# A change to a kernel

A Trainium2 kernel in raw Bass for eight cores. Each change is traced through the code before it is run; then its result is given, and at the end why.

## The reference

~~~python
import numpy as np
import jax
import jax.numpy as jnp
def _softmax(x, axis=-1):
    return jax.nn.softmax(x, axis=axis)
def _gelu(x):
    return jax.nn.gelu(x, approximate=True)
def _silu(x):
    return jax.nn.silu(x)
def _sigmoid(x):
    return jax.nn.sigmoid(x)
def _layernorm(x, axis=-1, eps=1e-5):
    m = jnp.mean(x, axis=axis, keepdims=True)
    v = jnp.var(x, axis=axis, keepdims=True)
    return (x - m) / jnp.sqrt(v + eps)
def _scatter_add(tgt, idx, src, axis=0):
    return tgt.at[idx].add(src)
def _segment_sum(src, seg, n):
    return jax.ops.segment_sum(src, seg, n)
kernel_name = 'mk_seq_preln_d1_jaxref_2048_50e964'
def setup_inputs(seed: int = 0):
    np.random.seed(seed)
    _w = jnp.asarray
    def _L0_attn_setup():
        import jax, jax.numpy as jnp
        import numpy as np
        EPS = 1e-06
        def rms_norm(x, weight):
            xf = x.astype(jnp.float32)
            normed = xf * jax.lax.rsqrt(jnp.mean(xf * xf, axis=-1, keepdims=True) + EPS)
            return normed.astype(x.dtype) * weight
        B, S, E = (2, 4096, 2048)
        H, D, M = (16, 128, 1024)
        key = jax.random.key(seed)
        ks = jax.random.split(key, 8)
        std = 0.02
        return {'query_input': jax.random.normal(ks[0], (B, S, E), dtype=jnp.float32), 'W_in': jax.random.normal(ks[1], (H * D, E), dtype=jnp.float32) * std, 'W_q': jax.random.normal(ks[2], (D, D), dtype=jnp.float32) * std, 'W_k': jax.random.normal(ks[3], (D, D), dtype=jnp.float32) * std, 'W_v': jax.random.normal(ks[4], (D, D), dtype=jnp.float32) * std, 'stored_patterns': jax.random.normal(ks[5], (H, M, D), dtype=jnp.float32) * std, 'norm_query_w': jnp.ones((E,), dtype=jnp.float32), 'norm_retrieved_w': jnp.ones((H * D,), dtype=jnp.float32), 'beta': jnp.asarray(1.0, dtype=jnp.float32)}
    _L0_attn_in = _L0_attn_setup()
    def _L0_ffn_setup():
        import jax, jax.numpy as jnp
        import numpy as np
        HIDDEN = 2048
        INTER = 8192
        B, S = (4, 1024)
        def _qmatmul(x, w_int8, scale):
            y = jnp.einsum('bsh,ho->bso', x, w_int8.astype(x.dtype))
            return y * scale
        key = jax.random.key(seed)
        ks = jax.random.split(key, 7)
        x = jax.random.normal(ks[0], (B, S, HIDDEN), dtype=jnp.float32)
        w_gate = jax.random.randint(ks[1], (HIDDEN, INTER), -128, 128, dtype=jnp.int32).astype(jnp.int8)
        w_up = jax.random.randint(ks[2], (HIDDEN, INTER), -128, 128, dtype=jnp.int32).astype(jnp.int8)
        w_down = jax.random.randint(ks[3], (INTER, HIDDEN), -128, 128, dtype=jnp.int32).astype(jnp.int8)
        s_gate = jax.random.uniform(ks[4], (INTER,), dtype=jnp.float32) * 0.02 + 0.001
        s_up = jax.random.uniform(ks[5], (INTER,), dtype=jnp.float32) * 0.02 + 0.001
        s_down = jax.random.uniform(ks[6], (HIDDEN,), dtype=jnp.float32) * 0.02 + 0.001
        return {'x': x, 'w_gate': w_gate, 'w_up': w_up, 'w_down': w_down, 's_gate': s_gate, 's_up': s_up, 's_down': s_down}
    _L0_ffn_in = _L0_ffn_setup()
    _d = {
        "L0_attn_query_input": _L0_attn_in["query_input"],
        "L0_attn_W_in": _L0_attn_in["W_in"],
        "L0_attn_W_q": _L0_attn_in["W_q"],
        "L0_attn_W_k": _L0_attn_in["W_k"],
        "L0_attn_W_v": _L0_attn_in["W_v"],
        "L0_attn_stored_patterns": _L0_attn_in["stored_patterns"],
        "L0_attn_norm_query_w": _L0_attn_in["norm_query_w"],
        "L0_attn_norm_retrieved_w": _L0_attn_in["norm_retrieved_w"],
        "L0_attn_beta": _L0_attn_in["beta"],
        "L0_ffn_w_gate": _L0_ffn_in["w_gate"],
        "L0_ffn_w_up": _L0_ffn_in["w_up"],
        "L0_ffn_w_down": _L0_ffn_in["w_down"],
        "L0_ffn_s_gate": _L0_ffn_in["s_gate"],
        "L0_ffn_s_up": _L0_ffn_in["s_up"],
        "L0_ffn_s_down": _L0_ffn_in["s_down"],
    }
    _x0 = _d["L0_attn_query_input"]
    _d["L0_attn_query_input"] = jax.random.normal(jax.random.fold_in(jax.random.key(seed), 1), (2, 4096, 2048), dtype=_x0.dtype)
    del _x0
    return _d
def reference(L0_attn_query_input, L0_attn_W_in, L0_attn_W_q, L0_attn_W_k, L0_attn_W_v, L0_attn_stored_patterns, L0_attn_norm_query_w, L0_attn_norm_retrieved_w, L0_attn_beta, L0_ffn_w_gate, L0_ffn_w_up, L0_ffn_w_down, L0_ffn_s_gate, L0_ffn_s_up, L0_ffn_s_down):
    def _L0_attn_ref(query_input, W_in, W_q, W_k, W_v, stored_patterns, norm_query_w, norm_retrieved_w, beta):
        import jax, jax.numpy as jnp
        import numpy as np
        EPS = 1e-06
        def rms_norm(x, weight):
            xf = x.astype(jnp.float32)
            normed = xf * jax.lax.rsqrt(jnp.mean(xf * xf, axis=-1, keepdims=True) + EPS)
            return normed.astype(x.dtype) * weight
        B, S, E = query_input.shape
        H, M, D = stored_patterns.shape
        normed_q = rms_norm(query_input, norm_query_w)
        proj = normed_q @ W_in.T
        q = proj.reshape(B, S, H, D) @ W_q.T
        k = stored_patterns @ W_k.T
        v = stored_patterns @ W_v.T
        b = jax.nn.sigmoid(beta)
        scores = jnp.einsum('bshd,hmd->bhsm', q * b, k)
        probs = jax.nn.softmax(scores, axis=-1)
        attn_out = jnp.einsum('bhsm,hmd->bshd', probs, v)
        attn_flat = attn_out.reshape(B, S, H * D)
        retrieved = rms_norm(attn_flat, norm_retrieved_w)
        return retrieved + query_input
    def _L0_ffn_ref(x, w_gate, w_up, w_down, s_gate, s_up, s_down):
        import jax, jax.numpy as jnp
        import numpy as np
        HIDDEN = 2048
        INTER = 8192
        B, S = (4, 1024)
        def _qmatmul(x, w_int8, scale):
            y = jnp.einsum('bsh,ho->bso', x, w_int8.astype(x.dtype))
            return y * scale
        gate = jax.nn.silu(_qmatmul(x, w_gate, s_gate))
        up = _qmatmul(x, w_up, s_up)
        fuse = gate * up
        return _qmatmul(fuse, w_down, s_down)
    x = L0_attn_query_input
    x = x + _L0_attn_ref(_layernorm(x, axis=-1), L0_attn_W_in, L0_attn_W_q, L0_attn_W_k, L0_attn_W_v, L0_attn_stored_patterns, L0_attn_norm_query_w, L0_attn_norm_retrieved_w, L0_attn_beta)
    x = x + _L0_ffn_ref(_layernorm(x, axis=-1), L0_ffn_w_gate, L0_ffn_w_up, L0_ffn_w_down, L0_ffn_s_gate, L0_ffn_s_up, L0_ffn_s_down)
    return x
~~~

## The kernel

This version passes the check below. Parts that the changes do not touch are left out, as marked.

~~~python
# ... lines 1 to 5 stand in the diff
from concourse.bass_utils import run_bass_kernel_spmd
F32 = mybir.dt.float32
BF16 = mybir.dt.bfloat16
I8 = mybir.dt.int8
I32 = mybir.dt.int32
U8 = mybir.dt.uint8
AF = mybir.ActivationFunctionType
ALU = mybir.AluOpType
NCORE = 8
T = 1024
NT = 8
HT = 512
E = 2048
EC = 16
H = 16
D = 128
M = 1024
MC = 8
II = 8192
IC = 64
NQ = 4
EPS_LN = 1e-5
EPS_RMS = 1e-6
# ... lines 29 to 34 left out
O_NS = 117248
O_PAT = 125440
O_FUSE = 0
O_SG = 131072
O_NQT = 133632
O_X = 166400
O_T3 = 182784
# ... lines 42 to 50 stand in the diff
        self.n = 0
        self.ops = []
        self.seen = {}
    def wait(self, *toks):
        for tok in toks:
            if tok is None:
                continue
            sem, val = tok
            if self.seen.get(id(sem), 0) >= val:
                continue
            self.seen[id(sem)] = val
            self.ops.append(lambda En, s=sem, v=val: En.wait_ge(s, v))
    def do(self, fn, *toks):
        self.wait(*toks)
        self.ops.append(fn)
    def tick(self, fn, *toks):
        self.wait(*toks)
        self.n += 1
        self.ops.append(lambda En, fn=fn, s=self.sem: fn(En).then_inc(s, 1))
        return (self.sem, self.n)
class Slot:
    def __init__(self, sem):
        self.sem = sem
        self.n = 0
    def dma(self, lane, dst, src, *toks):
        lane.wait(*toks)
        self.n += 16
        lane.ops.append(lambda En, d=dst, s=src, h=self.sem: En.dma_start(out=d, in_=s).then_inc(h, 16))
        return (self.sem, self.n)
def _build_nc():
    nc = bass.Bass("TRN2", target_bir_lowering=False)
    def din(name, shape, dt):
# ... lines 83 to 102 stand in the diff
    with ctx:
        def sb(name, cols, dt):
            return ctx.enter_context(nc.sbuf_tensor(name, [128, cols], dt))
# ... lines 106 to 120 stand in the diff
        mv1 = sb("mv1_s", NT * 2, F32)
        u1 = sb("u1_s", NT * 2, F32)
        r1 = sb("r1_s", NT * 2, F32)
        c1 = sb("c1_s", NT * 4, F32)
        ssq = sb("ssq_s", 2 * NT, F32)
        ssm = sb("ssm_s", NT, F32)
        rq = sb("rq_s", NT, F32)
        mv2 = sb("mv2_s", NT * 2, F32)
        r2 = sb("r2_s", NT, F32)
        n2 = sb("n2_s", NT, F32)
        nwa = sb("nwa_s", 8, F32)
        nwb = sb("nwb_s", 8, F32)
        nwi = sb("nwi_s", 8, I32)
# ... lines 134 to 138 left out
        PSb = PS.bitcast(BF16)
        def sem(name):
            return ctx.enter_context(nc.semaphore(name))
        pe = Lane(sem("pe"))
        act = Lane(sem("act"))
# ... lines 144 to 153 stand in the diff
        s_wr = Slot(sem("dwr"))
        s_spill = [Slot(sem("dsp%d" % i)) for i in range(NT)]
        s_wd = [Slot(sem("dwd%d" % i)) for i in range(8)]
        s_sd = Slot(sem("dsd"))
        s_xg = [Slot(sem("dxg%d" % i)) for i in range(3)]
        s_xr = [Slot(sem("dxr%d" % i)) for i in range(4)]
        s_out = [Slot(sem("dout%d" % i)) for i in range(4)]
        def bank(b, n=512, at=0):
            return PS[:, b * 512 + at: b * 512 + at + n]
        bank_free = [[] for _ in range(8)]
        xb = [fv(O_X, 2048), fv(O_X + 8192, 2048), fv(O_A + 16384, 2048), fv(O_A + 24576, 2048)]
        xg = [fv(O_X, 2048), fv(O_X + 8192, 2048), fv(O_PAT, 2048)]
        ns = [bv(O_NS, 2048), bv(O_NS + 4096, 2048)]
# ... lines 167 to 171 left out
        pj = [bv(O_PJ + i * 1024, 512) for i in range(2)]
        A = bv(O_A, NT * E)
        A3 = A.rearrange("p (j c) -> p j c", c=E)
        nqT = [bv(O_NQT + hf * 16384, 8192).rearrange("p (ec t) -> p ec t", t=HT) for hf in range(2)]
        x1T = nqT
# ... lines 177 to 190 stand in the diff
            slots += [(0, h), (1, h)]
        slots += [(1, h) for h in range(A_ONLY)]
        NS = len(slots)
        w_heads = []
        w_index = []
        for hf, h in slots:
            if not w_heads or w_heads[-1] != h:
                w_heads.append(h)
            w_index.append(len(w_heads) - 1)
        e_heads = []
        for hf, h in slots:
            if h not in e_heads:
                e_heads.append(h)
        t_w = {}
        w_done = {}
        t_pat = {}
        pat_done = {}
        def load_w(n):
            if n < len(w_heads) and n not in t_w:
                t_w[n] = s_w[n % 4].dma(pool, wb[n % 4], win_d[w_heads[n]], w_done.get(n - 4))
# ... lines 211 to 216 stand in the diff
        load_pat(1)
# ... lines 218 to 237 stand in the diff
            for i in range(i0, i1):
                t = dve.tick(lambda En, i=i: En.bn_stats(st[:, i * 6:(i + 1) * 6],
                                                         xt[:, i * 512:(i + 1) * 512]))
            if i1 == 4:
                t = dve.tick(lambda En: En.bn_aggr(mv, st), t)
            return t
        t_c1 = [None] * NT
        t_nqs = [None] * NT
        nsfree = [None, None]
        t_nqT = [[], []]
        def ln_in(j, i0=0, i1=4):
            u, mv = u1[:, 2 * j:2 * j + 2], mv1[:, 2 * j:2 * j + 2]
            t = moments(xb[j % 4], j % 4, mv, i0, i1, t_x[j])
            if i1 < 4:
                return None
            dve.do(lambda En: En.tensor_scalar(u[:, 0:1], mv[:, 1:2], EPS_LN, None, ALU.add), t)
            return dve.tick(lambda En: En.tensor_scalar(u[:, 1:2], mv[:, 1:2], 1.0 + EPS_RMS,
                                                        EPS_RMS * EPS_LN, ALU.mult, ALU.add), t)
        def ln_cols(j, t):
            mv, r, c = mv1[:, 2 * j:2 * j + 2], r1[:, 2 * j:2 * j + 2], c1[:, 4 * j:4 * j + 4]
            t_nb = dve.tick(lambda En: En.tensor_scalar(c[:, 0:1], mv[:, 0:1], r[:, 1:2], -1.0,
                                                        ALU.mult, ALU.mult), t)
            dve.do(lambda En: En.tensor_scalar(c[:, 1:2], mv[:, 0:1], r[:, 0:1], -1.0, ALU.mult, ALU.mult))
            t_c1[j] = dve.tick(lambda En: En.tensor_scalar(c[:, 2:3], r[:, 0:1], 1.0, None, ALU.add))
            return t_nb
        def ln_apply(j, t_nb):
            r, c = r1[:, 2 * j:2 * j + 2], c1[:, 4 * j:4 * j + 4]
            t_nqs[j] = act.tick(lambda En: En.activation(ns[j % 2], xb[j % 4], AF.Identity, bias=c[:, 0:1],
                                                         scale=r[:, 1:2]), t_nb, t_x[j], nsfree[j % 2])
        def transposed(b, src, k0, n, *toks):
            pb = PSb[:, b * 1024: b * 1024 + n * 128]
# ... lines 269 to 289 stand in the diff
                    t = act.tick(lambda En, i=i: En.activation(nqT[hf][:, k0 + i, o:o + 128], pb[:, i, :], AF.Identity,
                                                               scale=nqw[:, k0 + i:k0 + i + 1]))
            bank_free[b] = [t]
            t_nqT[hf].append(t)
        def first_rows():
            t_s = [None] * 4
            for j in range(4):
                u, r = u1[:, 2 * j:2 * j + 2], r1[:, 2 * j:2 * j + 2]
                t = ln_in(j)
                t = dve.tick(lambda En, u=u: En.reciprocal(u, u), t)
                t_s[j] = act.tick(lambda En, u=u, r=r: En.sqrt(r, u), t)
                if j >= 1:
                    nqT_part(j - 1, 0, 8, 2 * ((j - 1) % 2))
                t_nb = ln_cols(j, t_s[j])
                ln_apply(j, t_nb)
# ... lines 305 to 311 stand in the diff
                if j == 2:
                    kv(0, 0, act, 4)
                    kv(0, 1, act, 5)
            nqT_part(3, 0, 8, 2)
            nqT_part(3, 8, 8, 3, act)
            kv(0, 2, dve, 6)
            kv(0, 3, dve, 7)
        def second_rows():
            jobs = {}
            def at(s, p, f):
                jobs.setdefault((s, p), []).append(f)
            tk = {}
# ... lines 324 to 356 stand in the diff
        t_v = {}
        def kv(n, c, eng, b=7):
            h = e_heads[n]
            pat = patb[n % 2]
            pe.wait(t_pat[n], tg[0], *bank_free[b])
            if c < 2:
                t = pe.tick(lambda En: En.matmul(bank(b), gm[:], pat[:, c * 512:(c + 1) * 512],
                                                 start=True, stop=True))
                dst = kT[:, h * M + c * 512: h * M + (c + 1) * 512]
                src = bank(b)
            else:
# ... lines 368 to 374 stand in the diff
                        t = pe.tick(f)
                g = h * MC + (c - 2) * 4
                dst = v3[:, g:g + 4, 0:D]
                src = bank(b).rearrange("p (g d) -> p g d", d=D)
            if c == 3:
                pat_done[n] = t
                load_pat(n + 2)
            if eng is act:
                t = act.tick(lambda En: En.activation(dst, src, AF.Copy), t)
            else:
                t = dve.tick(lambda En: En.tensor_copy(dst, src), t)
            bank_free[b] = [t]
            (t_kT if c < 2 else t_v).setdefault(h, []).append(t)
        t_pj = {}
        def proj(s, k0, k1):
            hf, h = slots[s]
            n = w_index[s]
            if k0 == 0:
                pe.wait(t_w[n], *t_nqT[hf], *bank_free[6])
            w = wb[n % 4]
            for ec in range(k0, k1):
                f = lambda En, ec=ec: En.matmul(bank(6), w[:, ec * 128:(ec + 1) * 128], nqT[hf][:, ec, :],
                                                start=(ec == 0), stop=(ec == EC - 1))
                if ec < EC - 1:
                    pe.do(f)
            if k1 == EC:
                t = pe.tick(f)
                if s + 1 == NS or w_index[s + 1] != n:
                    w_done[n] = t
                    load_w(n + 4)
                t_pj[s] = dve.tick(lambda En: En.tensor_copy(pj[s % 2], bank(6)), t)
                bank_free[6] = [t_pj[s]]
        t_exp = {}
        def scores(s, p):
            hf, h = slots[s]
            b = 2 * (p % 2)
            pe.wait(t_pj[s], t_kT[h][p // 2], *bank_free[b], *bank_free[b + 1])
# ... lines 412 to 423 left out
        t_A = [None, None]
        def values(s, j):
            hf, h = slots[s]
            b = 4 + j // 2
            o = (j % 2) * 132
            if j % 2 == 0:
                pe.wait(*bank_free[b])
            pe.wait(t_exp[s], *t_v[h], t_ones)
# ... lines 432 to 439 left out
            if j % 2 == 1:
                u3 = bank(b, 264).rearrange("p (j c) -> p j c", c=132)
                j0 = hf * 4 + j - 1
# ... lines 443 to 445 left out
                t = dve.tick(lambda En: En.tensor_tensor(A3[:, j0:j0 + 2, h * 128:(h + 1) * 128], u3[:, :, 0:128],
                                                         r.unsqueeze(2).to_broadcast([128, 2, 128]), ALU.mult),
                             t, *(t_nqs if hf else t_nqs[:4]))
                bank_free[b] = [t]
                t_A[hf] = t
        t_spill = [None] * NT
        t_x1T = [[], []]
        t_x1n = [None] * NT
        def load_x(j, *toks):
            t_x[j] = s_xg[j % 3].dma(sp, xg[j % 3], x_d[j], *toks)
        def squares(j, c, *toks):
            n = 1024
            t = act.tick(lambda En: En.activation(ns[j % 2][:, 0:n], A3[:, j, c * n:(c + 1) * n], AF.Square,
                                                  accum_out=ssq[:, 2 * j + c:2 * j + c + 1]), nsfree[j % 2], *toks)
            nsfree[j % 2] = t
            t_ssq[(j, c)] = t
        t_ssq = {}
        def x1T_part(hf, j, k0, b):
            pb, t = transposed(b, ns[j % 2], k0, 8, t_x1n[j])
            if k0 == 8:
                nsfree[j % 2] = t
            o = (j % 4) * 128
            t = dve.tick(lambda En: En.tensor_copy(x1T[hf][:, k0:k0 + 8, o:o + 128], pb), t)
            bank_free[b] = [t]
            t_x1T[hf].append(t)
# ... lines 471 to 557 stand in the diff
            for p in range(4):
                scores(s, p)
                if s + 1 < NS and p < 2:
                    proj(s + 1, 8 * p, 8 * p + 8)
                if nxt is not None:
                    kv(nxt, p, act if p % 2 else dve)
                if s > 0:
# ... lines 565 to 574 stand in the diff
        NI = len(items)
        t_wg = {}
        up_done = {}
        t_fuse = [None] * IC
        sgs = [bv(O_ET, 1024), bv(O_ET + 2048, 1024), bv(O_T3, 1024), bv(O_SG, 1024)]
        sg_free = [None] * 4
        def load_gu(i):
            if i >= NI:
                return
            ic = items[i][0]
# ... lines 585 to 590 left out
            t_wg[i] = (s_w[a].dma(pool, wb[a], wg_d[ic], *f0), s_w[b].dma(pool, wb[b], wu_d[ic], *f0))
        load_gu(0)
        load_gu(1)
        def item(i, late=None):
            ic, hfs = items[i]
# ... lines 596 to 602 left out
            wg, wu = wb[(2 * i) % 4], wb[(2 * i) % 4 + 1]
            for k, (b0, w) in enumerate(((bg, wg), (bu, wu))):
                pe.wait(t_wg[i][k])
                for n, hf in enumerate(hfs):
                    pe.wait(*bank_free[b0 + n], *t_x1T[hf])
                    for hc in range(EC):
                        f = lambda En, n=n, hf=hf, hc=hc, b0=b0, w=w: En.matmul(
                            bank(b0 + n), w[:, hc * 128:(hc + 1) * 128], x1T[hf][:, hc, :],
                            start=(hc == 0), stop=(hc == EC - 1))
                        if n == nh - 1 and hc == EC - 1:
# ... lines 613 to 615 left out
                if k == 0:
                    t_g = t
                    if late is not None:
                        late()
                else:
                    t_u = t
            up_done[i] = t_u
            load_gu(i + 2)
# ... lines 624 to 633 stand in the diff
                bank_free[bu + n] = [t]
            t_fuse[ic] = t
        pv_done = [None]
        def tail_values():
            for j in range(4):
                values(NS - 1, j)
            pv_done[0] = (pe.sem, pe.n)
        for i in range(NI):
            if i == 0:
# ... lines 643 to 654 stand in the diff
        ob = [fv(O_X + 12288, 512), fv(O_X + 14336, 512), fv(O_NQT + 28672, 512), fv(O_NQT + 30720, 512)]
        h_end = up_done[NI - 1]
        g_end = t_x1n[5:] + t_spill[5:]
        t_sd = s_sd.dma(sp, sdt, sd_d, t_gend)
        NG = NQ * 16
        t_wd = {}
        wd_done = {}
        def load_wd(g):
            if g < NG and g not in t_wd:
                toks = [wd_done.get(g - 8)]
                if g < 8:
                    toks += g_end if g < 3 else [h_end]
                t_wd[g] = s_wd[g % 8].dma(pool, wdb[g % 8], wd_d[g // 16, g % 16], *toks)
# ... lines 668 to 675 left out
        def load_xr(k):
            if k < len(pairs):
                q, j = pairs[k]
                t_xr[k] = s_xr[k % 4].dma(act, xr[k % 4], x1sp_d[j][:, q * 512:(q + 1) * 512],
                                          t_spill[j], ep.get(k - 4), h_end)
        for k in range(4):
            load_xr(k)
        def epilogue(k, t):
            q, j = pairs[k]
            o = ob[k % 4]
            t = dve.tick(lambda En: En.tensor_tensor(o, bank(j), sdt[:, q * 512:(q + 1) * 512], ALU.mult),
# ... lines 687 to 693 left out
        def down(q, g, j, c):
            ic = g * 4 + c
# ... lines 696 to 698 left out
        for q in range(NQ):
            for g in range(14):
                pe.wait(t_wd[q * 16 + g], *[t_fuse[g * 4 + c] for c in range(4)])
                for j in jorder:
                    if g == 0:
                        pe.wait(*bank_free[j])
# ... lines 705 to 710 left out
            pe.wait(t_wd[q * 16 + 14], t_wd[q * 16 + 15], *t_fuse[56:])
# ... lines 712 to 723 left out
        for k in range(len(pairs) - 4, len(pairs)):
            sp.wait(t_out[k])
        blk = ctx.enter_context(nc.Block())
        blk.tensor(lambda En: [f(En) for f in pe.ops])
        blk.scalar(lambda En: [f(En) for f in act.ops])
        blk.vector(lambda En: [f(En) for f in dve.ops])
        blk.sync(lambda En: [f(En) for f in sp.ops])
        blk.gpsimd(lambda En: [f(En) for f in pool.ops])
    return nc
_NC_CACHE = [None]
def _get_nc():
    if _NC_CACHE[0] is None:
        _NC_CACHE[0] = _build_nc()
    return _NC_CACHE[0]
def _prepare(L0_attn_query_input, L0_attn_W_in, L0_attn_W_q, L0_attn_W_k, L0_attn_W_v,
             L0_attn_stored_patterns, L0_attn_norm_query_w, L0_attn_norm_retrieved_w,
             L0_attn_beta, L0_ffn_w_gate, L0_ffn_w_up, L0_ffn_w_down, L0_ffn_s_gate,
             L0_ffn_s_up, L0_ffn_s_down):
    def f32(a):
        return np.asarray(a, dtype=np.float32)
    x = np.ascontiguousarray(f32(L0_attn_query_input))
# ... lines 745 to 769 stand in the diff
        in_maps.append(dict(shared, x=xs))
    return in_maps, (B, S, E_)
def kernel(**inputs):
    in_maps, (B, S, E_) = _prepare(**inputs)
    nc = _get_nc()
    res = run_bass_kernel_spmd(nc, in_maps, core_ids=list(range(NCORE)))
    outs = [np.asarray(res.results[c]["out"], dtype=np.float32).reshape(T, E_) for c in range(NCORE)]
    return np.concatenate(outs, axis=0).reshape(B, S, E_)
~~~

## The check

Each version is built for the chip and then run in the instruction-level simulator with its race detector on. The run must end, and the outputs must be finite and agree with the reference within bounds. A version can fail by a data race, a semaphore race, a deadlock, NaN or inf, wrong values, a read of memory that it has not written, or a refusal by the build. The simulator fills memory that was never written with NaN and refuses most reads of bytes that still belong to an earlier tile. The race detector takes semaphore waits and drains, with what follows from them, as order. Queue order serves between TensorE's matmuls and transposes, except in the row-tile case below; on another engine it does not order a compute instruction's write after an earlier compute instruction's read, whatever the distance. It also counts as data races, when nothing orders them, two engines on one PSUM bank and 32-partition quadrant, reads included; two matmuls from different row tiles of one tiling mode into one bank and quadrant; and two Pool instructions in which different Q7 cores both read or both write the same 16 partitions, the cores being counted from each operand's start partition. A wait on an engine's compute instruction covers its earlier compute instructions. Most reads of SBUF or PSUM bytes last written under another tensor's name are refused, padding included.

## Change 1, to the kernel above

~~~diff
--- before.py
+++ after.py
@@ -1,5 +1,4 @@
 import numpy as np
-import ml_dtypes
 from contextlib import ExitStack
 import concourse.bass as bass
 import concourse.mybir as mybir
@@ -42,9 +41,8 @@
 O_WR = 184832
 O_W = 193024
 ARENA = 209408
-A_ONLY = 8
-B_START = 2
-N_HALF = 10
+A_ONLY = 10
+N_HALF = 14
 class Lane:
     def __init__(self, sem):
         self.sem = sem
@@ -83,20 +81,14 @@
         return nc.dram_tensor(name, shape, dt, kind="ExternalInput").ap()
     x_d = din("x", [NT, 128, E], F32)
     win_d = din("winT", [H, 128, E], F32)
-    wq_d = din("wq", [128, 128], F32)
-    wk_d = din("wk", [128, 128], F32)
-    wvT_d = din("wvT", [128, 128], F32)
+    mats_d = din("mats", [128, 512], F32)
+    cols_d = din("cols", [128, 1 + EC + 2 * IC], F32)
     patT_d = din("patT", [H, 128, M], F32)
-    nqw_d = din("nqw", [128, EC], F32)
     wr_d = din("wr", [128, E], F32)
     sd_d = din("sd", [128, E], F32)
-    sgc_d = din("sgc", [128, IC], F32)
-    suc_d = din("suc", [128, IC], F32)
-    beta_d = din("beta", [128, 1], F32)
     wg_d = din("wg", [IC, 128, E], I8)
     wu_d = din("wu", [IC, 128, E], I8)
     wd_d = din("wd", [NQ, 16, 128, E], I8)
-    id_d = din("ident", [128, 128], BF16)
     out_d = nc.dram_tensor("out", [NT, 128, E], F32, kind="ExternalOutput").ap()
     x1sp_d = nc.dram_tensor("x1sp", [NT, 128, E], F32, kind="ExternalOutput").ap()
     ctx = ExitStack()
@@ -106,15 +98,14 @@
         AR = sb("arena", ARENA, U8)
         ARb = AR.bitcast(BF16)
         ARf = AR.bitcast(F32)
-        ident = sb("ident_s", 128, BF16)
-        wq = sb("wq_s", 128, BF16)
-        wk = sb("wk_s", 128, BF16)
-        wvT = sb("wvT_s", 128, BF16)
+        mats = sb("mats_s", 512, BF16)
+        wk, wq, wvT, ident = [mats[:, i * 128:(i + 1) * 128] for i in range(4)]
         gm = sb("gm_s", 128, BF16)
-        nqw = sb("nqw_s", EC, F32)
-        sgc = sb("sgc_s", IC, F32)
-        suc = sb("suc_s", IC, F32)
-        beta = sb("beta_s", 1, F32)
+        cols = sb("cols_s", 1 + EC + 2 * IC, F32)
+        beta = cols[:, 0:1]
+        nqw = cols[:, 1:1 + EC]
+        sgc = cols[:, 1 + EC:1 + EC + IC]
+        suc = cols[:, 1 + EC + IC:1 + EC + 2 * IC]
         bsig = sb("bsig_s", 1, F32)
         rs = sb("rs_s", 16, F32)
         bns = sb("bns_s", 4 * 24, F32)
@@ -144,10 +135,8 @@
         dve = Lane(sem("dve"))
         pool = Lane(sem("pool"))
         sp = Lane(sem("sp"))
-        s_const = Slot(sem("dconst"))
-        s_beta = Slot(sem("dbeta"))
-        s_sc = Slot(sem("dsc"))
-        s_small = Slot(sem("dsmall"))
+        s_cols = Slot(sem("dcols"))
+        s_mats = Slot(sem("dmats"))
         s_x = [Slot(sem("dx%d" % i)) for i in range(4)]
         s_w = [Slot(sem("dw%d" % i)) for i in range(4)]
         s_pat = [Slot(sem("dp%d" % i)) for i in range(2)]
@@ -177,14 +166,11 @@
         t3 = fv(O_T3, 512)
         wr = fv(O_WR, 2048)
         t_x = [None] * NT
+        t_cols = s_cols.dma(act, cols[:], cols_d)
+        t_mats = s_mats.dma(pool, mats[:], mats_d)
         for j in range(4):
             t_x[j] = s_x[j].dma(sp, xb[j], x_d[j])
-        t_beta = s_beta.dma(act, beta[:], beta_d)
-        for dst, src in ((ident, id_d), (nqw, nqw_d)):
-            t_const = s_const.dma(act, dst[:], src)
-        for dst, src in ((wk, wk_d), (wq, wq_d), (wvT, wvT_d)):
-            t_small = s_small.dma(pool, dst[:], src)
-        t_bsig = act.tick(lambda En: En.activation(bsig[:], beta[:], AF.Sigmoid), t_beta)
+        t_bsig = act.tick(lambda En: En.activation(bsig[:], beta, AF.Sigmoid), t_cols)
         t_ones = dve.tick(lambda En: En.memset(v3[:, :, D:VW], 1.0))
         slots = [(0, h) for h in range(A_ONLY)]
         for h in range(A_ONLY, H):
@@ -211,6 +197,7 @@
         def load_pat(n):
             if n < H and n not in t_pat:
                 t_pat[n] = s_pat[n % 2].dma(pool, patb[n % 2], patT_d[e_heads[n]], pat_done.get(n - 2))
+        pool.wait(t_x[0])
         load_pat(0)
         load_w(0)
         pool.wait(t_x[3])
@@ -218,20 +205,22 @@
         load_w(1)
         load_w(2)
         load_w(3)
-        def newton(dst, src, n, steps, *toks):
-            yi = nwi[:, 0:n]
-            t = dve.tick(lambda En: En.tensor_scalar(yi, src.bitcast(I32), 1, None,
-                                                     ALU.logical_shift_right), *toks)
-            t = dve.tick(lambda En: En.tensor_scalar(dst.bitcast(I32), yi, -1.0, 1597463007.0,
-                                                     ALU.mult, ALU.add), t)
-            return newton_steps(dst, src, n, steps, t)
-        def newton_steps(dst, src, n, steps, t):
-            ya, yb = nwa[:, 0:n], nwb[:, 0:n]
-            for _ in range(steps):
-                t = dve.tick(lambda En: En.tensor_tensor(ya, dst, dst, ALU.mult), t)
-                t = dve.tick(lambda En: En.scalar_tensor_tensor(yb, ya, -0.5, src, ALU.mult, ALU.mult), t)
-                t = dve.tick(lambda En: En.scalar_tensor_tensor(dst, yb, 1.5, dst, ALU.add, ALU.mult), t)
-            return t
+        def newton(dst, src, n, tok):
+            ya, yb, yi = nwa[:, 0:n], nwb[:, 0:n], nwi[:, 0:n]
+            def op(f):
+                def run():
+                    tok[0] = dve.tick(f, tok[0])
+                return run
+            ops = [op(lambda En: En.tensor_scalar(yi, src.bitcast(I32), 1, None, ALU.logical_shift_right)),
+                   op(lambda En: En.tensor_scalar(dst.bitcast(I32), yi, -1.0, 1597463007.0, ALU.mult, ALU.add))]
+            for _ in range(3):
+                ops += [op(lambda En: En.tensor_tensor(ya, dst, dst, ALU.mult)),
+                        op(lambda En: En.scalar_tensor_tensor(yb, ya, -0.5, src, ALU.mult, ALU.mult)),
+                        op(lambda En: En.scalar_tensor_tensor(dst, yb, 1.5, dst, ALU.add, ALU.mult))]
+            return ops
+        def run_all(fs):
+            for f in fs:
+                f()
         def moments(xt, k, mv, i0, i1, *toks):
             st = bns[:, k * 24:(k + 1) * 24]
             dve.wait(*toks)
@@ -269,21 +258,21 @@
             pe.wait(*bank_free[b], *toks)
             for i in range(n):
                 f = lambda En, i=i: En.transpose(pb[:, i * 128:(i + 1) * 128],
-                                                 src[:, (k0 + i) * 128:(k0 + i + 1) * 128], ident[:])
+                                                 src[:, (k0 + i) * 128:(k0 + i + 1) * 128], ident)
                 if i < n - 1:
                     pe.do(f)
                 else:
                     t = pe.tick(f)
             return pb.rearrange("p (k t) -> p k t", t=128), t
         def nqT_part(j, k0, n, b, eng=dve):
-            pb, t = transposed(b, ns[j % 2], k0, n, t_nqs[j], t_const)
+            pb, t = transposed(b, ns[j % 2], k0, n, t_nqs[j], t_mats)
             if k0 + n == EC:
                 nsfree[j % 2] = t
             hf, o = j // 4, (j % 4) * 128
             if eng is dve:
                 w3 = nqw[:, k0:k0 + n].unsqueeze(2).to_broadcast([128, n, 128])
                 t = dve.tick(lambda En: En.tensor_tensor(nqT[hf][:, k0:k0 + n, o:o + 128], pb, w3, ALU.mult),
-                             t, t_const)
+                             t, t_cols)
             else:
                 act.wait(t)
                 for i in range(n):
@@ -305,7 +294,7 @@
                 if j >= 1:
                     nqT_part(j - 1, 8, 8, 2 * ((j - 1) % 2) + 1, act)
                 if j == 1:
-                    t = pe.tick(lambda En: En.matmul(bank(7, 128), wk[:], wq[:], start=True, stop=True), t_small)
+                    t = pe.tick(lambda En: En.matmul(bank(7, 128), wk, wq, start=True, stop=True), t_mats)
                     tg[0] = dve.tick(lambda En: En.tensor_scalar(gm[:], bank(7, 128), bsig[:, 0:1], None, ALU.mult),
                                      t, t_bsig)
                     bank_free[7] = [tg[0]]
@@ -324,33 +313,27 @@
             def nw(jj, part):
                 d, u = r1[:, 2 * jj:2 * jj + 4], u1[:, 2 * jj:2 * jj + 4]
                 if part == 0:
-                    tk[jj] = newton(d, u, 4, 1, tk[jj + 1])
+                    tk[jj] = [tk[jj + 1]]
+                    tk["ops"] = newton(d, u, 4, tk[jj])
+                    run_all(tk["ops"][:5])
                 else:
-                    t = newton_steps(d, u, 4, 2, tk[jj])
+                    run_all(tk["ops"][5:])
+                    t = tk[jj][0]
                     for j in (jj, jj + 1):
                         tk[j] = ln_cols(j, t)
             def stats(j, i0, i1):
                 tk[j] = ln_in(j, i0, i1)
-            for k, jj in ((0, 4), (1, 6)):
-                s0 = B_START + 2 * k if k == 0 else B_START + 1
-                for j in (jj, jj + 1):
-                    for i in (0, 2):
-                        if k == 0:
-                            s, p = s0, 2 * (j - jj) + i // 2
-                        else:
-                            s, p = (s0, 2 + i // 2) if j == jj else (s0 + 1, i // 2)
-                        at(s, p, lambda j=j, i=i: stats(j, i, i + 2))
-            at(B_START + 1, 0, lambda: nw(4, 0))
-            at(B_START + 1, 1, lambda: nw(4, 1))
-            at(B_START + 1, 1, lambda: ln_apply(4, tk[4]))
-            at(B_START + 1, 3, lambda: ln_apply(5, tk[5]))
-            at(B_START + 3, 0, lambda: nw(6, 0))
-            at(B_START + 3, 1, lambda: nw(6, 1))
-            at(B_START + 3, 1, lambda: ln_apply(6, tk[6]))
-            at(B_START + 4, 0, lambda: ln_apply(7, tk[7]))
-            for i, j in enumerate(range(4, NT)):
-                at(B_START + 2 + i, 2, lambda j=j: nqT_part(j, 0, 8, 6))
-                at(B_START + 2 + i, 3, lambda j=j: nqT_part(j, 8, 8, 6))
+            for j, s, p in ((4, 2, 0), (5, 2, 2), (6, 4, 0), (7, 5, 0)):
+                at(s, p, lambda j=j: stats(j, 0, 2))
+                at(s, p + 1, lambda j=j: stats(j, 2, 4))
+            for jj, s in ((4, 3), (6, 6)):
+                at(s, 0, lambda jj=jj: nw(jj, 0))
+                at(s, 1, lambda jj=jj: nw(jj, 1))
+            for j, s, p in ((4, 3, 2), (5, 3, 3), (6, 6, 3), (7, 7, 1)):
+                at(s, p, lambda j=j: ln_apply(j, tk[j]))
+            for j, k0, s, p in ((4, 0, 4, 2), (4, 8, 4, 3), (5, 0, 5, 2), (5, 8, 6, 2),
+                                (6, 0, 7, 2), (6, 8, 8, 2), (7, 0, 8, 3), (7, 8, 9, 2)):
+                at(s, p, lambda j=j, k0=k0: nqT_part(j, k0, 8, 6))
             return jobs
         t_kT = {}
         tg = [None]
@@ -368,7 +351,7 @@
                 for i in range(4):
                     mc = (c - 2) * 4 + i
                     f = lambda En, i=i, mc=mc: En.matmul(bank(b, 128, i * 128), pat[:, mc * 128:(mc + 1) * 128],
-                                                         wvT[:], start=True, stop=True)
+                                                         wvT, start=True, stop=True)
                     if i < 3:
                         pe.do(f)
                     else:
@@ -471,87 +454,101 @@
         def rows_g(hf, banks):
             j0 = hf * 4
             js = [j0 + i for i in range(4)]
-            for c in (0, 1):
-                for j in js:
-                    if (j, c) not in t_ssq:
-                        squares(j, c, t_A[hf])
-                        if j % 2 == 1:
-                            yield
+            steps = []
+            tok = {}
+            for jj in (j0, j0 + 2):
+                steps.append([lambda j=j: squares(j, 1 - hf, t_A[hf]) for j in (jj, jj + 1)])
             q, m = rq[:, j0:j0 + 4], ssm[:, j0:j0 + 4]
             s2 = ssq[:, 2 * j0:2 * j0 + 8].rearrange("p (j c) -> p j c", c=2)
-            t = dve.tick(lambda En: En.tensor_tensor(m, s2[:, :, 0], s2[:, :, 1], ALU.add),
-                         *[t_ssq[(j, c)] for j in js for c in (0, 1)])
-            t = dve.tick(lambda En: En.tensor_scalar(m, m, 1.0 / E, EPS_RMS, ALU.mult, ALU.add), t)
-            t_rq = newton(q, m, 4, 3, t)
-            yield
-            late = []
-            def some(n):
-                for _ in range(min(n, len(late))):
-                    f = late.pop(0)
-                    if f is not None:
-                        f()
-            for jj in (j0, j0 + 2):
-                pair = (jj, jj + 1)
-                for j in pair:
-                    x = xg[j % 3]
-                    c = c1[:, 4 * j:4 * j + 4]
-                    dve.wait(t_x[j], t_c1[j], t_rq)
-                    for hh in range(4):
-                        cs = slice(hh * 512, (hh + 1) * 512)
-                        t = dve.tick(lambda En, cs=cs, j=j: En.scalar_tensor_tensor(
-                            t3, A3[:, j, cs], rq[:, j:j + 1], wr[:, cs], ALU.mult, ALU.mult), t, t_wr)
-                        t = dve.tick(lambda En, cs=cs, x=x, c=c: En.scalar_tensor_tensor(
-                            x[:, cs], x[:, cs], c[:, 2:3], t3, ALU.mult, ALU.add), t)
-                        if hh % 2 == 1:
-                            some(1)
-                            yield
-                    t_spill[j] = s_spill[j].dma(sp, x1sp_d[j], x, t)
-                    t = moments(x, j % 4, mv2[:, 2 * j:2 * j + 2], 0, 4, t)
-                    some(1)
-                    yield
-                m2 = mv2[:, 2 * jj:2 * jj + 4].rearrange("p (j k) -> p j k", k=2)
-                u = u1[:, 2 * jj:2 * jj + 2]
-                t = dve.tick(lambda En, u=u, m2=m2: En.tensor_scalar(u, m2[:, :, 1], EPS_LN, None, ALU.add), t)
-                t = newton(r2[:, jj:jj + 2], u, 2, 3, t)
-                t = dve.tick(lambda En, jj=jj, m2=m2: En.scalar_tensor_tensor(n2[:, jj:jj + 2], m2[:, :, 0], -1.0,
-                                                                r2[:, jj:jj + 2], ALU.mult, ALU.mult), t)
-                some(8)
-                for j in pair:
-                    t_x1n[j] = act.tick(lambda En, j=j: En.activation(ns[j % 2], xg[j % 3], AF.Identity,
-                                                                      bias=n2[:, j:j + 1], scale=r2[:, j:j + 1]),
-                                        t, nsfree[j % 2])
-                    if j + 3 < NT:
-                        load_x(j + 3, t_spill[j], t_x1n[j])
-                    yield
-                late.append(None)
-                for j in pair:
-                    for k0 in (0, 8):
-                        late.append(lambda j=j, k0=k0: x1T_part(hf, j, k0, banks[(k0 // 8) % len(banks)]))
-            yield
-            while late:
-                some(1)
-                yield
-        def step(gen):
-            if gen is not None:
-                next(gen, None)
+            t_rq = [None]
+            def mean():
+                t_rq[0] = dve.tick(lambda En: En.tensor_tensor(m, s2[:, :, 0], s2[:, :, 1], ALU.add),
+                                   *[t_ssq[(j, c)] for j in js for c in (0, 1)])
+                t_rq[0] = dve.tick(lambda En: En.tensor_scalar(m, m, 1.0 / E, EPS_RMS, ALU.mult, ALU.add), t_rq[0])
+            nw = newton(q, m, 4, t_rq)
+            steps += [[mean] + nw[:5], nw[5:]]
+            def scaled(j, hh):
+                cs = slice(hh * 512, (hh + 1) * 512)
+                tok["t3"] = dve.tick(lambda En: En.scalar_tensor_tensor(
+                    t3, A3[:, j, cs], rq[:, j:j + 1], wr[:, cs], ALU.mult, ALU.mult),
+                    t_rq[0], t_wr, tok.get("t3"))
+            def summed(j, hh):
+                x, c = xg[j % 3], c1[:, 4 * j:4 * j + 4]
+                cs = slice(hh * 512, (hh + 1) * 512)
+                tok["t3"] = dve.tick(lambda En: En.scalar_tensor_tensor(
+                    x[:, cs], x[:, cs], c[:, 2:3], t3, ALU.mult, ALU.add), t_x[j], t_c1[j], tok["t3"])
+                tok[(j, hh)] = tok["t3"]
+                if hh == 3:
+                    t_spill[j] = s_spill[j].dma(sp, x1sp_d[j], x, tok["t3"])
+            def norm_ops(j):
+                x, st, mv = xg[j % 3], bns[:, (j % 4) * 24:(j % 4) * 24 + 24], mv2[:, 2 * j:2 * j + 2]
+                u = u1[:, 2 * j:2 * j + 1]
+                ops = []
+                tk = tok[j] = [None]
+                def stats(i):
+                    tk[0] = dve.tick(lambda En: En.bn_stats(st[:, i * 6:(i + 1) * 6], x[:, i * 512:(i + 1) * 512]),
+                                     tok[(j, i)])
+                def aggr():
+                    tk[0] = dve.tick(lambda En: En.bn_aggr(mv, st), tk[0])
+                def var():
+                    tk[0] = dve.tick(lambda En: En.tensor_scalar(u, mv[:, 1:2], EPS_LN, None, ALU.add), tk[0])
+                def shift():
+                    tk[0] = dve.tick(lambda En: En.scalar_tensor_tensor(
+                        n2[:, j:j + 1], mv[:, 0:1], -1.0, r2[:, j:j + 1], ALU.mult, ALU.mult), tk[0])
+                ops = [lambda i=i: stats(i) for i in range(4)]
+                return ops + [aggr, var] + newton(r2[:, j:j + 1], u, 1, tk) + [shift]
+            def x1n(j):
+                t_x1n[j] = act.tick(lambda En: En.activation(ns[j % 2], xg[j % 3], AF.Identity,
+                                                             bias=n2[:, j:j + 1], scale=r2[:, j:j + 1]),
+                                    tok[j][0], nsfree[j % 2])
+                if j + 3 < NT:
+                    load_x(j + 3, t_spill[j], t_x1n[j])
+            fill = []
+            gaps = [1, 1, 1, 1, 1, 3, 5, 5]
+            for j in js:
+                for hh in range(4):
+                    st = []
+                    for k, f in enumerate((scaled, summed)):
+                        st.append(lambda f=f, j=j, hh=hh: f(j, hh))
+                        n = gaps[2 * hh + k]
+                        st += fill[:n]
+                        fill = fill[n:]
+                    steps.append(st)
+                steps[-1] += fill
+                fill = norm_ops(j)
+            steps += [fill[:4], fill[4:]]
+            base = 4
+            for i, j in enumerate(js):
+                at = base + 4 * (i + 2) + 1 if i < 3 else len(steps) + 1
+                while len(steps) < at + 5:
+                    steps.append([])
+                steps[at].append(lambda j=j: x1n(j))
+                for k, k0 in ((3, 0), (4, 8)):
+                    steps[at + k].append(lambda j=j, k0=k0: x1T_part(hf, j, k0, banks[(k0 // 8) % len(banks)]))
+            while not steps[-1]:
+                steps.pop()
+            return steps
         first_rows()
         for j in range(4, NT):
             t_x[j] = s_x[j % 4].dma(sp, xb[j % 4], x_d[j], t_nqs[j - 4], t_w[1])
         t_wr = s_wr.dma(sp, wr, wr_d)
-        for dst, src in ((sgc, sgc_d), (suc, suc_d)):
-            t_sc = s_sc.dma(sp, dst[:], src)
         proj(0, 0, EC)
         jobs = second_rows()
-        side = None
+        side = []
+        n_side = 0
         for s in range(NS):
             hf, h = slots[s]
-            if s == NS - 2 * A_ONLY:
+            if h == A_ONLY and hf == 0:
                 for j in range(4):
-                    jobs[(s + j, 0)] = [lambda j=j, t=t_A[0]: squares(j, 0, t)]
+                    jobs[(s + j, 3)] = [lambda j=j, t=t_A[0]: squares(j, 0, t)]
+            if s == NS - A_ONLY + 1:
+                for j in range(4, NT):
+                    jobs[(s + 2 * (j - 4), 2)] = [lambda j=j, t=t_A[1]: squares(j, 1, t)]
             if s == NS - A_ONLY:
                 for j in range(3):
                     load_x(j, t_nqs[NT - 1], pat_done[H - 1])
                 side = rows_g(0, [7])
+                n_side = len(side)
             nxt = None
             if s + 1 < NS and slots[s + 1][0] == 0:
                 nxt = e_heads.index(slots[s + 1][1])
@@ -565,10 +562,12 @@
                     values(s - 1, p)
                 for f in jobs.get((s, p), ()):
                     f()
-                step(side)
-        for _ in side:
-            pass
+                k = 4 * (s - (NS - A_ONLY)) + p + 1
+                while side and (n_side - len(side)) * (4 * A_ONLY - 4) < n_side * k:
+                    run_all(side.pop(0))
+        assert not side
         side = rows_g(1, [6, 7])
+        n_side = len(side)
         fuse = bv(O_FUSE, IC * T).rearrange("p (ic t) -> p ic t", t=T)
         items = [(ic, (0,)) for ic in range(N_HALF)] + [(ic, (1,)) for ic in range(N_HALF)]
         items += [(ic, (0, 1)) for ic in range(N_HALF, IC)]
@@ -624,10 +623,10 @@
             z = (i % 2) if i < 2 * N_HALF + 4 else 2 + i % 2
             sg = sgs[z][:, 0:512 * nh]
             t_s = act.tick(lambda En: En.activation(sg, bank(bg, 512 * nh), AF.Silu, scale=sgc[:, ic:ic + 1]),
-                           t_g, t_sc, sg_free[z], pv_done[0])
+                           t_g, t_cols, sg_free[z], pv_done[0])
             c0 = hfs[0] * 512
             t = dve.tick(lambda En: En.scalar_tensor_tensor(fuse[:, ic, c0:c0 + 512 * nh], bank(bu, 512 * nh),
-                                                            suc[:, ic:ic + 1], sg, ALU.mult, ALU.mult), t_u, t_s, t_sc)
+                                                            suc[:, ic:ic + 1], sg, ALU.mult, ALU.mult), t_u, t_s, t_cols)
             sg_free[z] = t
             for n in range(nh):
                 bank_free[bg + n] = [t_s]
@@ -643,12 +642,11 @@
                 item(0, tail_values)
             else:
                 if i == N_HALF:
-                    for _ in side:
-                        pass
+                    assert not side
                     t_gend = (dve.sem, dve.n)
                 item(i)
-                for _ in range(4):
-                    step(side)
+                while side and (n_side - len(side)) * (N_HALF - 2) < n_side * i:
+                    run_all(side.pop(0))
         sdt = fv(O_WR, 2048)
         wdb = [bv(O_X + i * 4096, 2048) for i in range(3)] + [bv(O_NQT + i * 4096, 2048) for i in range(5)]
         xr = [fv(O_NQT + 20480 + i * 2048, 512) for i in range(4)]
@@ -745,25 +743,21 @@
     B, S, E_ = x.shape
     xt = x.reshape(B * S, E_)
     winT = np.ascontiguousarray(f32(L0_attn_W_in).reshape(H, 128, EC, 128).transpose(0, 3, 2, 1)).reshape(H, 128, E)
-    wq = np.ascontiguousarray(f32(L0_attn_W_q))
-    wk = np.ascontiguousarray(f32(L0_attn_W_k))
-    wvT = np.ascontiguousarray(f32(L0_attn_W_v).T)
+    mats = np.ascontiguousarray(np.concatenate(
+        [f32(L0_attn_W_k), f32(L0_attn_W_q), f32(L0_attn_W_v).T, np.eye(128, dtype=np.float32)], axis=1))
     patT = np.ascontiguousarray(f32(L0_attn_stored_patterns).transpose(0, 2, 1))
-    nqw = np.ascontiguousarray(f32(L0_attn_norm_query_w).reshape(EC, 128).T)
+    cols = np.ascontiguousarray(np.concatenate(
+        [np.broadcast_to(f32(L0_attn_beta).reshape(1, 1), (128, 1)), f32(L0_attn_norm_query_w).reshape(EC, 128).T,
+         f32(L0_ffn_s_gate).reshape(IC, 128).T, f32(L0_ffn_s_up).reshape(IC, 128).T], axis=1))
     wr = np.ascontiguousarray(np.broadcast_to(f32(L0_attn_norm_retrieved_w), (128, E)))
     sd = np.ascontiguousarray(np.broadcast_to(f32(L0_ffn_s_down), (128, E)))
-    sgc = np.ascontiguousarray(f32(L0_ffn_s_gate).reshape(IC, 128).T)
-    suc = np.ascontiguousarray(f32(L0_ffn_s_up).reshape(IC, 128).T)
-    beta = np.ascontiguousarray(np.broadcast_to(f32(L0_attn_beta).reshape(1, 1), (128, 1)))
     wg8 = np.asarray(L0_ffn_w_gate, dtype=np.int8)
     wu8 = np.asarray(L0_ffn_w_up, dtype=np.int8)
     wd8 = np.asarray(L0_ffn_w_down, dtype=np.int8)
     wg = np.ascontiguousarray(wg8.reshape(EC, 128, IC, 128).transpose(2, 1, 0, 3)).reshape(IC, 128, E)
     wu = np.ascontiguousarray(wu8.reshape(EC, 128, IC, 128).transpose(2, 1, 0, 3)).reshape(IC, 128, E)
     wd = np.ascontiguousarray(wd8.reshape(16, 4, 128, NQ, 512).transpose(3, 0, 2, 1, 4)).reshape(NQ, 16, 128, E)
-    ident = np.eye(128, dtype=ml_dtypes.bfloat16)
-    shared = dict(winT=winT, wq=wq, wk=wk, wvT=wvT, patT=patT, nqw=nqw, wr=wr, sd=sd,
-                  sgc=sgc, suc=suc, beta=beta, wg=wg, wu=wu, wd=wd, ident=ident)
+    shared = dict(winT=winT, mats=mats, cols=cols, patT=patT, wr=wr, sd=sd, wg=wg, wu=wu, wd=wd)
     in_maps = []
     for c in range(NCORE):
         xs = np.ascontiguousarray(xt[c * T:(c + 1) * T].reshape(NT, 128, E))
~~~

### Trace

1. Hunks in order.
- Imports: `ml_dtypes` goes; `A_ONLY` 8 to 10, `N_HALF` 10 to 14, `B_START` removed.
- Constants: seven small DRAM inputs become `mats` [128,512] and `cols` [128,145]; SBUF tensors and semaphores merge into `s_cols` and `s_mats`.
- `pool.wait(t_x[0])` added before `load_pat(0)`.
- `newton` returns a list of closures over a token cell; `newton_steps` goes.
- `second_rows` gets a new job table; bank 6, `ns`, `u1`, `r1`, `c1`.
- `rows_g` becomes a list of steps; `t3`, `xg`, `ssq`, `bns`, `mv2`, `n2`, `r2`, banks 6 and 7.
- Main loop: early squares for both halves, paced `side`.
- Gate/up loop: new pacing and an assert.
- `_prepare`: host concatenations.

2. Constants. `cols` goes fp32 to fp32 on the ACT queue; `mats` goes fp32 to bf16 on the Pool queue, where the Trainium skill (DMA page) places casting DMAs. Each has its own slot, one DMA, final value 16. The host order is wk, wq, wvT, eye, matching `wk, wq, wvT, ident = ...`; `cols` widths are 1+16+64+64 = 145, matching the slices. Readers: sigmoid waits `t_cols`, the gm matmul `t_mats`, transposes `t_mats`, the DVE scaling `t_cols`. The ACT form of `nqT_part` has no `t_cols` wait of its own, but ACT already waited on it for `t_bsig`. `wvT` in `kv` waits `tg[0]`, which follows the matmul that waited `t_mats`. Clean.

3. Slot list with `A_ONLY = 10`. Slots 0..9 are (0,0)..(0,9). Slots 10..21 are (0,10),(1,10),...,(0,15),(1,15). Slots 22..31 are (1,0)..(1,9). NS = 32. So hf 1 visits heads 8 and 9 at slots 30 and 31; with 8 those heads stood among the pairs.

4. Second-row jobs. stats(4) at (2,0),(2,1), stats(5) at (2,2),(2,3); `nw(4,0)` at (3,0) uses `tk[5]`, set at (2,3). stats(6), stats(7) finish at (4,1) and (5,1); `nw(6,0)` is at (6,0). ln_apply 4,5,6,7 at (3,2),(3,3),(6,3),(7,1); is `ns[0]` overwritten by row 6 before row 4's transposes? Row 4's second half is issued at (4,3) and sets `nsfree[0]`; row 6's write waits it. Row 5 ends at (6,2), before row 7 at (7,1). The last transposed part is (9,2), and `proj(11)`, the first of hf 1, is issued in slot 10. Bank 6 alternates with `proj` at p<2 through `bank_free[6]`. Holds.

5. `newton` scratch. Every op waits the previous token in the cell. Do two lists interleave on `nwa`, `nwb`, `nwi`? In `rows_g`, norm_ops gives 4+2+8... the newton list is 2+3·3 = 11 ops, so 4+2+11+1 = 18, and `gaps` sums to 1+1+1+1+1+3+5+5 = 22. For the first three rows of a half all 18 are consumed inside the next row's steps, the last row's list goes into the two trailing steps, and a row's first newton op waits its own `var` tick, later than the previous list. A DVE token wait covers earlier DVE instructions, so the write-after-read on scratch is ordered.

6. `t3` chain: `scaled` waits `tok.get("t3")`, the previous `summed` that read it. For hf 1 the dictionary is new, but `t_rq[0]` is a DVE tick after hf 0's last `summed`. Closed by that token.

7. Length and pacing for hf 0. Four first steps, 16 row steps, two trailing: 22. x1n lands at 13, 17, 21, then 27, and the list ends at 32. Step i runs at the first k with 36·i < 32·k. Step 31 needs k = 35, below 40, so `assert not side` holds. For hf 1: 31·12 = 372 < 32·13 = 416, so at i = 13 the list empties before the `N_HALF` assert.

8. Could the early squares overwrite an `ns` that still holds x1n data? Row 0: x1n at k 15, (25,2), parts at k 19 and 20; squares(6) on `ns[0]` is at (27,2). Row 1: x1n k 20, parts k 23, 24; squares(7) on `ns[1]` is at (29,2). Row 3's x1n is also at (29,2), but jobs run before `side`. Row 2 occupies k 24..29 on `ns[0]`, after squares(6) at k 23. No overlap.

9. Early squares for hf 0: `h == A_ONLY and hf == 0` gives s = 10; `squares(j, 0, t_A[0])` reads columns 0..1023, heads 0..7. At the start of s = 10 values(8) is done. Those columns are complete.

10. Early squares for hf 1: `if s == NS - A_ONLY + 1` gives s = 23, jobs at (23,2),(25,2),(27,2),(29,2) calling `squares(j, 1, t)` with `t=t_A[1]` captured there. c = 1 reads `A3[:, j, 1024:2048]`, heads 8..15. Are heads 8 and 9 written for rows 4..7? `values(s - 1, p)` for slot 30 runs in s = 31, and slot 31 in `tail_values`. `t_A[1]` at s = 23 is from values(21), head 15. So columns 1024..1279 of rows 4..7 are read before `values` writes them. `rows_g(1)` only calls `squares(j, 1 - hf, ...)`, c = 0, so nothing recomputes c = 1.

11. What do those bytes hold? `A` starts at O_A with 4096 bytes per row; rows 4..5 begin at O_A+16384 and rows 6..7 at O_A+24576, exactly `xb[2]` and `xb[3]`, last loaded with x rows 6 and 7 in fp32. They are written, and through the same arena tensor, so a never-written refusal does not apply. Read as bf16, every second element is the low 16 bits of a normal fp32 sample: a nearly arbitrary exponent. About a quarter have magnitudes whose square exceeds fp32, and about 1 in 256 have the all-ones exponent, mostly NaN. Each row has 128 such halves per partition, so essentially every `ssq` becomes inf or NaN.

12. Is it also a race? The later DVE writes of heads 8 and 9 wait on PE, which waits `t_exp[30]` and `t_exp[31]`; the exponentials are in the omitted lines, but if they tick on ACT, as the name suggests, they follow every squares job. The earlier x DMAs were awaited by ACT in `ln_apply`. So the access is ordered, only in the wrong sequence.

13. Propagation: `mean` adds the inf, `newton` on inf gives yb = -inf and dst = ∓inf, and rows 4..7 carry NaN or inf through `scaled` into x1 and the output. Square itself already puts inf into `ns` and `accum_out`.

14. Weighing: constants, tokens, pacing and buffers close. The one fault is certain on every schedule: stale fp32 bits squared as bf16 for hf 1, heads 8 and 9. The forecast is non-finite numbers first, with finite wrong values or a refusal of the stale read less likely.

Verdict before the run: it produces NaN or inf (chance of passing: 3 in 100).

### Result

The version produced NaN or inf.

~~~text
NonfiniteError: arena has 65 nan elements, 0.049591064453125%
~~~

## Trying a fix

Step 10 found the fault and step 11 its bytes. The message's percentage makes the operand 131,072 elements, one 128 by 1024 `squares` read. Its 128 × 128 stale low halves at 1 in 256 predict 64 NaNs; 65 were seen. The row-half 1 split must fall at `A_ONLY * 128`.

~~~diff
--- before.py
+++ after.py
@@ -438,6 +438,7 @@
             t_x[j] = s_xg[j % 3].dma(sp, xg[j % 3], x_d[j], *toks)
         def squares(j, c, *toks):
-            n = 1024
-            t = act.tick(lambda En: En.activation(ns[j % 2][:, 0:n], A3[:, j, c * n:(c + 1) * n], AF.Square,
+            cut = 1024 if j < 4 else A_ONLY * 128
+            lo, n = (cut, E - cut) if c else (0, cut)
+            t = act.tick(lambda En: En.activation(ns[j % 2][:, 0:n], A3[:, j, lo:lo + n], AF.Square,
                                                   accum_out=ssq[:, 2 * j + c:2 * j + c + 1]), nsfree[j % 2], *toks)
             nsfree[j % 2] = t
~~~

For rows 4 to 7 the early squares now read heads 10 to 15, finished in slot 22. The late ones read heads 0 to 9 from item 1 on, after `tail_values`, and take the final `t_A[1]` when called. Both parts still cover 2048 columns once, and 1280 fit in `ns`. Rows 0 to 3 and the step counts stay. The remaining risk is a second fault, chiefly where 14 half items write `fuse` over arena regions whose offsets are left out. Chance of passing: 87 in 100.

The patched version passed the check.

The run confirms that splitting rows 4 to 7 at `A_ONLY * 128` removes the non-finite numbers, and that the feared fault around `fuse` does not show; the patched version was not run on a chip. It cures the fault. What it gives up is the early squaring of 256 columns per row. The literal 1024 for rows 0 to 3 still needs `A_ONLY` of at least 9, since only values(`A_ONLY - 2`) precedes the captured `t_A[0]`.

## Why change 1 failed

A reduction may read a column only after the write that fills it, and what it waits for must cover that write. Here the order of `slots` decides which heads are finished, and `A_ONLY` sets that order, while `squares` split the row at a fixed 1024. The earlier kernel squared half 1 only in `rows_g(1)`, after the slot loop, so the split did not matter there. A chip executing the failing lines would also square stale bits (not run).

The trace in hindsight. The forecast was right, by the right cause. Step 10 decided it, and step 11's "about 1 in 256" predicts the count well. The total in the message is the size of the Square operand, so it likely reports the read itself, ahead of the propagation in step 13.

Step 1 is false in "seven small DRAM inputs": the diff merges eight, `wq`, `wk`, `wvT`, `ident`, `nqw`, `sgc`, `suc` and `beta`; nothing rests on that count. Step 5 is false in "`gaps` sums to 1+1+1+1+1+3+5+5 = 22": the sum is 18, exactly the 18 operations. Step 7 is false in "at i = 13 the list empties": 31·12 = 372 is already below 32·12 = 384, so it empties at i = 12. Both conclusions stand, and the patched version, which keeps these lists and their pacing, passed. Step 12 rests on left-out exponential lines; the results do not settle it.

To carry over. When a work order is lengthened or permuted and a reduction is moved earlier, list which slot writes each column that the reduction reads and confirm that its captured token covers the last of those writes.
